# A change to a kernel

A Trainium2 kernel in raw Bass. Each change is traced through the code before it is run; then its result is given, and at the end why.

## The inputs

From the reference program:

~~~python
kernel_name = 'mk_xattn_ffn_d1_seqx_r2_80f759'
_drawn_inputs = setup_inputs
def setup_inputs(seed: int=0):
    np.random.seed(seed)
    _w = jnp.asarray
    def _rec_inputs():
        import jax
        import jax.numpy as jnp
        _rk = jax.random.key(seed)
        x = -0.000125 + 0.9999 * jax.random.normal(jax.random.fold_in(_rk, 1), (8, 100, 512), jnp.float32)
        _lenS = 100 - jax.random.randint(jax.random.fold_in(_rk, 7), (8,), 0, max(1, 100 // 4) + 1, jnp.int32)
        _lenS2 = 722 - jax.random.randint(jax.random.fold_in(_rk, 8), (8,), 0, max(1, 722 // 4) + 1, jnp.int32)
        _ctx_1024P = jax.random.normal(jax.random.fold_in(_rk, 11), (8, 16, 512), jnp.float32)
        _ctx_1024c = jax.random.dirichlet(jax.random.fold_in(_rk, 511), 0.3 * jnp.ones((16,), jnp.float32), (8, 722))
        _ctx_1024t = jnp.einsum('bsk,bkd->bsd', _ctx_1024c, _ctx_1024P)
        _ctx_1024t = _ctx_1024t * jax.lax.rsqrt(jnp.mean(jnp.square(_ctx_1024t)) + 1e-12) * 0.953939
        ctx_1024 = -1.78809e-06 + 0.0312453 * (_ctx_1024t + 0.3 * jax.random.normal(jax.random.fold_in(_rk, 611), (8, 722, 512), jnp.float32))
        return (x, ctx_1024)
    x, ctx_1024 = _rec_inputs()
    def _L0_xattn_setup():
        import jax, jax.numpy as jnp
        import numpy as np
        E, T, H, F = (16, 1024, 512, 2048)
        key = jax.random.key(seed)
        kx, k1, k2, k3 = jax.random.split(key, 4)
        s = 1.0 / np.sqrt(H)
        return {'x': jax.random.normal(kx, (E, T, H), dtype=jnp.float32), 'w1': jax.random.normal(k1, (E, F, H), dtype=jnp.float32) * s, 'v1': jax.random.normal(k2, (E, F, H), dtype=jnp.float32) * s, 'w2': jax.random.normal(k3, (E, F, H), dtype=jnp.float32) * s}
    _L0_xattn_all = _L0_xattn_setup()
    _L0_xattn_in = {k: v for k, v in _L0_xattn_all.items() if k in ()}
    del _L0_xattn_all
    def _L0_ffn_setup():
        import jax, jax.numpy as jnp
        import numpy as np
        B, S, D, F, E = (2, 1024, 512, 1024, 16)
        key = jax.random.key(seed)
        k = jax.random.split(key, 4)
        scale1 = float(np.sqrt(2.0 / D))
        scale2 = float(np.sqrt(2.0 / F))
        return {'h': jax.random.normal(k[0], (B, S, D), dtype=jnp.float32), 'router_w': jax.random.normal(k[1], (D, E), dtype=jnp.float32) * (1.0 / np.sqrt(D)), 'w1': jax.random.normal(k[2], (E, D, F), dtype=jnp.float32) * scale1, 'b1': jnp.zeros((E, F), dtype=jnp.float32), 'w2': jax.random.normal(k[3], (E, F, D), dtype=jnp.float32) * scale2, 'b2': jnp.zeros((E, D), dtype=jnp.float32)}
    _L0_ffn_all = _L0_ffn_setup()
    _L0_ffn_in = {k: v for k, v in _L0_ffn_all.items() if k in ('router_w', 'w1', 'b1', 'w2', 'b2')}
    del _L0_ffn_all
    return {'x': x, 'ctx_1024': ctx_1024, 'L0_ffn_router_w': _L0_ffn_in['router_w'], 'L0_ffn_w1': _L0_ffn_in['w1'], 'L0_ffn_b1': _L0_ffn_in['b1'], 'L0_ffn_w2': _L0_ffn_in['w2'], 'L0_ffn_b2': _L0_ffn_in['b2']}
def setup_inputs(seed=0):
    import zlib
    import numpy as np
    out = dict(_drawn_inputs(seed))
    spreads = {'L0_ffn_b1': (0.0, 0.416), 'L0_ffn_b2': (0.0, 0.407)}
    factors = {}
    for name, (base, spread) in spreads.items():
        noise = np.random.default_rng([zlib.crc32(name.encode()), seed]).standard_normal(out[name].shape)
        drawn = base * np.exp(spread * noise) if base else spread * noise
        out[name] = jnp.asarray(drawn.astype(out[name].dtype))
    for name, factor in factors.items():
        out[name] = (out[name] * factor).astype(out[name].dtype)
    return out
~~~

## The kernel

This version passes the check below. Parts that the changes do not touch are left out, as marked.

~~~python
from contextlib import ExitStack
import numpy as np
import concourse.bass as bass
from concourse import mybir
F32 = mybir.dt.float32
I32 = mybir.dt.int32
U32 = mybir.dt.uint32
ALU = mybir.AluOpType
ACT = mybir.ActivationFunctionType
AX = mybir.AxisListType
P = 128
NB, T, D, S = 8, 100, 512, 722
E, F = 16, 1024
TOK = NB * T
KD = D // P
KF = F // P
SC = -(-S // P)
CW = [min(P, S - P * c) for c in range(SC)]
HC = SC // 2
SA = HC * P
REST = CW[-1] // 16 * 16
U = 32
Q = P // U
DQ = D // Q
FQ = F // Q
CAP = TOK + U
PER = CAP // U
SLOTS = 4
HEAD_END = 5
MAXU = SLOTS + E - 1 + -(-(TOK - E + 1) // U)
BY_SP = 14
XW = DQ + 4
ROW = Q * XW
EPS = 1e-5
EARLY = (0, 0, 1, 1, 1, 2, 4, 3)
C_ID, C_NH = 0, P
C_ONE = P + 1
C_TRI = C_ONE + P
C_EM = C_TRI + T
C_PAD = C_EM + E
PADS = E // Q
C_OWN = C_PAD + PADS
C_UPTO = C_OWN + Q
C_LEAST = C_UPTO + E * E
C_MORE = C_LEAST + E
C_J = C_MORE + E
C_LEFT = C_J + 1
C_TOK = C_LEFT + E
C_SEL = C_TOK + NB * Q
C_ALL = C_SEL + P
# ... lines 51 to 61 left out
    head = np.arange(E) < SLOTS
# ... lines 63 to 69 left out
def build(nc, x, ctx_main, ctx_rest, ctxT_a, ctxT_b, router, w1, b1, w2, b2, consts, out):
    rows = nc.dram_tensor("rows", (E * CAP, ROW), F32).ap()
    out_q = out.rearrange("b t (q d) -> (b t q) d", q=Q)
    with ExitStack() as stack:
        def sb(name, shape, dt=F32):
            return stack.enter_context(nc.sbuf_tensor(name, shape, dt))
        def sem(name):
            return stack.enter_context(nc.semaphore(name))
        def sems(name, n):
            return [sem(f"{name}{i}") for i in range(n)]
# ... lines 80 to 84 left out
        area = sb("area", [P, 2 * (SC * D + KD * S)])
# ... lines 86 to 91 left out
        xnT = sb("xnT", [P, KD, T])
        hidT = sb("hidT", [P, SC, T])
        tT = sb("tT", [P, KD, T])
        row = sb("row", [T, 2, ROW])
        bn_x, ag_x, ve_x, rs_x = sb("bn_x", [T, 6]), sb("ag_x", [T, 2]), sb("ve_x", [T, 1]), sb("rs_x", [T, 1])
        bn_t, ag_t, ve_t, rs_t = sb("bn_t", [T, 6]), sb("ag_t", [T, 2]), sb("ve_t", [T, 1]), [
            row[:, i, :].rearrange("p (q d) -> p q d", q=Q)[:, :, DQ + 2] for i in range(2)]
        top_s = sb("top_s", [T, 1])
        top, cand, who, gate = sb("top", [T, 1]), sb("cand", [T, E]), sb("who", [T, 1]), sb("gate", [T, 1])
        hot, hot_sum = sb("hot", [T, E]), sb("hot_sum", [T, E])
        rank_tmp, rank = sb("rank_tmp", [T, E]), sb("rank", [T, 1])
        pos = [sb(f"pos{i}", [T, 1], U32) for i in range(2)]
        short = sb("short", [1, SLOTS])
        need, end_f = sb("need", [MAXU, E]), sb("end_f", [MAXU, E])
        done = sb("done", [MAXU, E])
        n_i, ends, starts = sb("n_i", [MAXU, E], I32), sb("ends", [1, E], I32), sb("starts", [1, E], I32)
        left, room = sb("left", [MAXU, E]), sb("room", [MAXU, E])
        unit_f, eof, colof = sb("unit_f", [MAXU, 2]), sb("eof", [1, MAXU], I32), sb("colof", [1, MAXU], I32)
        n_less = sb("n_less", [1, 2], I32)
        out_at = [sb(f"out_at{i}", [P, 1], U32) for i in range(2)]
        head = sb("head", [P, SLOTS, XW])
        warm = sb("warm", [1, 1])
        pad_of, pad_n = sb("pad_of", [P, PADS, Q])[:, :, :], sb("pad_n", [P, PADS])[:, :]
        nothing, pad_at = sb("nothing", [P, ROW]), sb("pad_at", [P, PADS], U32)
        used = 0
        def part(n):
            nonlocal used
            used += n
            return area[:, used - n:used]
        cur, curT = part(DQ), part(KD * U)
        h_pre, hT = part(KF * U), part(KF * U)
        y_out = part(2 * DQ).rearrange("p (r d) -> p r d", r=2)
        xr = part(MAXU * XW).rearrange("p (r d) -> p r d", r=MAXU)
        prefix = part(E * E)[0:MAXU, :].rearrange("p (e n) -> p e n", e=E)
        assert used <= 2 * (SC * D + KD * S)
        b2s = xs4[:, :, :].rearrange("p a d -> p (a d)").rearrange("p (e d) -> p e d", e=E)
        b2q = area[0:Q, 2 * (SC * D + KD * S) - E * DQ:]
        assert used + E * DQ <= 2 * (SC * D + KD * S) and E * DQ <= KD * S
        ident, neg_half = con[:, C_ID:C_ID + P], con[0:T, C_NH:C_NH + 1]
        ones_f = con[:, C_ONE:C_ONE + P]
        ones, tri = con[0:T, C_ONE:C_ONE + P], con[0:T, C_TRI:C_TRI + T]
# ... lines 133 to 138 left out
        sel = con[0:Q, C_SEL:C_SEL + P]
        bank = [stack.enter_context(nc.psum_tensor(f"bank{i}", [P, 512], F32)) for i in range(8)]
        p_xa, p_xb, p_xn, p_t, p_att, p_lg, p_rk, p_y = bank
        p_h, p_blk, p_b2 = p_xa, p_xn, (p_xb, p_att, p_t, p_xb)
        s_con0, s_zero = sem("s_con0"), sem("s_zero")
        s_ctxT = [sems(f"s_ctxT{i}_", 2) for i in range(2)]
        s_x, s_ctx = sems("s_x_in", 3), sems("s_ctx", 2)
        s_w1, s_w2 = ([sems(f"{n}_{i}_", 2) for i in range(SLOTS)] for n in ("s_w1", "s_w2"))
        s_b2, s_row = sem("s_b2"), sems("s_row", 2)
        s_unit4, s_near, s_mid, s_far, s_rest, s_blank = (
            sem(n) for n in ("s_unit4", "s_near", "s_mid", "s_far", "s_rest", "s_blank"))
        s_x1ps, s_tps, s_lgps = sems("s_x1ps", 2), sem("s_tps"), sem("s_lgps")
        s_xnps, s_att, s_rkps, s_cntps = sem("s_xnps"), sem("s_att"), sem("s_rkps"), sem("s_cntps")
        s_padv, s_pad_at, s_pad, s_nothing = sem("s_padv"), sem("s_pad_at"), sems("s_pad", PADS), sem("s_nothing")
# ... lines 153 to 156 left out
        s_bnt, s_agt, s_vet, s_rst = (sem(n) for n in ("s_bnt", "s_agt", "s_vet", "s_rst"))
        s_rsum, s_rwc, s_tops = sem("s_rsum"), sem("s_rwc"), sem("s_tops")
        s_x2, s_top, s_cand, s_who, s_hot = (sem(n) for n in ("s_x2", "s_top", "s_cand", "s_who", "s_hot"))
        s_mean, s_sum, s_rank, s_pos, s_gate = (
            sem(n) for n in ("s_mean", "s_sum", "s_rank", "s_pos", "s_gate"))
        s_tab, s_plan, s_eofps, s_eof, s_idx = (sem(n) for n in ("s_tab", "s_plan", "s_eofps", "s_eof", "s_idx"))
        s_pre, s_blk = sems("s_pre", SLOTS), sem("s_blk")
        s_conl, s_rw, s_b1 = sem("s_conl"), sem("s_rw"), sem("s_b1")
        s_empty, s_b2ps, s_b2v = sem("s_empty"), sem("s_b2ps"), sem("s_b2v")
# ... lines 166 to 168 left out
        s_done = sems("s_done", 2)
        s_apart_v, s_apart_p, s_apart_t = (sem(f"s_apart_{n}") for n in "vpt")
        block = stack.enter_context(nc.Block())
        def units(eng):
            return eng.value_load(ends[0:1, E - 1:E], min_val=SLOTS + E, max_val=MAXU)
        def load_unit(eng, j, signal):
            at = bass.ds(j, 1) if not isinstance(j, int) else slice(j, j + 1)
            col = eng.value_load(colof[0:1, at], min_val=0, max_val=E * PER - 1)
            eng.dma_start(xr[:, at, :].rearrange("p o d -> p (o d)"),
                          rows[bass.ds(col * U, U), :].rearrange("t (q d) -> q t d", q=Q)).then_inc(signal, 16)
        @block.sync
        def _(sp):
# ... lines 181 to 194 left out
            def load_weights(n):
                for _ in range(n):
                    load_half(*next(early_weights))
# ... lines 198 to 209 left out
            for b in range(NB):
# ... lines 211 to 213 left out
                        load_ctxT(b + 2, part)
                if b == 2:
                    sp.dma_start(b1s[:, :, :], b1).then_inc(s_b1, 16)
                load_weights(EARLY[b])
                if b + 2 < NB:
                    sp.wait_ge(s_att, b + 1)
                    load_ctx(b + 2)
                if b + 3 < NB:
                    sp.wait_ge(s_x2, b + 1)
                    load_x(b + 3)
                if b == NB - 1:
                    sp.wait_ge(s_x1ps[1], NB)
                    sp.dma_start(b2q.rearrange("q (e d) -> q e d", e=E),
                                 b2.rearrange("e (q d) -> q e d", q=Q)).then_inc(s_b2, 16)
            def apart():
                sp.sem_inc(s_apart_s, 1)
            load_weights(4 * SLOTS - sum(EARLY))
            sp.wait_ge(s_att, NB)
            for i in range(2):
                sp.wait_ge(s_row[i], 16 * (NB // 2))
            sp.wait_ge(s_pad[0], 16)
            sp.dma_start(xr[:, SLOTS, :], rows[U:2 * U, :].rearrange("t (q d) -> q t d", q=Q)).then_inc(s_unit4, 16)
            for i in range(1, PADS):
                sp.wait_ge(s_pad[i], 16)
            sp.wait_ge(s_eof, 2)
            with sp.Fori(SLOTS + 1, 8) as j:
                load_unit(sp, j, s_near)
            with sp.Fori(8, BY_SP) as j:
                load_unit(sp, j, s_mid)
            with sp.Fori(1, E // SLOTS) as g:
                for s in range(SLOTS):
                    before = sp.value_load(ends[0:1, bass.ds(SLOTS * g + (s - SLOTS), 1)],
# ... lines 246 to 255 left out
        def _(pe):
# ... lines 257 to 260 left out
            def transpose_x2(b):
                pe.wait_ge(s_x2, b + 1)
                for q in range(Q):
                    last = nc.tensor.transpose(p_t[:, T * q:T * q + T], row[:, b % 2, XW * q:XW * q + DQ],
                                               ident[0:T, 0:T])
                last.then_inc(s_tps, 1)
            def x1_products(b, part):
# ... lines 268 to 349 left out
            def transpose_tokens(j):
                pe.wait_ge(s_next, j + 1)
                pe.sem_inc(s_apart_t, 1)
                nc.tensor.transpose(p_blk[:, 0:P], cur, ident).then_inc(s_blk, 1)
            def spread_b2(i):
                nc.tensor.matmul(p_b2[i][:, :], sel, b2q[:, D * i:D * i + D], start=True, stop=True).then_inc(s_b2ps, 1)
            pe.sem_inc(s_y, 1)
            transpose_tokens(0)
            transpose_x2(NB - 1)
            first_layer(0, 0, 16)
            transpose_tokens(1)
            logits(NB - 1)
            pe.wait_ge(s_b2, 16)
            spread_b2(0)
            ranks(NB - 1)
            nc.tensor.matmul(p_lg[:, 0:E], ones, hot_sum[:, :], start=True, stop=False)
            nc.tensor.matmul(p_lg[:, 0:E], ones, hot[:, :], start=False, stop=True).then_inc(s_cntps, 1)
# ... lines 367 to 374 left out
            last.then_inc(s_eofps, 1)
            transpose_tokens(3)
            second_layer(1, 1, 16)
            spread_b2(1)
            first_layer(3, 3, 16)
            spread_b2(2)
            second_layer(2, 2, 16)
            pe.wait_ge(s_b2v, 1)
            spread_b2(3)
            transpose_tokens(4)
            pe.wait_ge(s_plan, 1)
            with pe.Fori(0, E // SLOTS) as g:
# ... lines 387 to 403 left out
        def _(act):
# ... lines 405 to 416 left out
            act.sem_inc(s_act, 1)
            act.wait_ge(s_nothing, 2)
            act.dma_start(rows.rearrange("(e n) d -> n e d", e=E)[0:U, 0:SLOTS, :],
                          nothing[0:U, :].unsqueeze(1).to_broadcast([U, SLOTS, ROW])).then_inc(s_empty, 16)
            copy_rows(p_xn, xnT, s_xnps, s_xnT, 0)
            for b in range(NB):
                gelu(b, 0)
# ... lines 424 to 432 left out
            def gelu_unit(j):
                act.wait_ge(s_y, j + 1)
                act.wait_ge(s_hb, j + 1)
                nc.scalar.activation(hT, h_pre, ACT.Gelu).then_inc(s_act, 1)
            nc.scalar.activation(warm[:, :], con[0:1, 0:1], ACT.Gelu)
            for j in range(3):
                gelu_unit(j)
            act.wait_ge(s_eof, 2)
            for i in range(2):
                act.wait_ge(s_row[i], 16 * (NB // 2))
            for i in range(PADS):
                act.wait_ge(s_pad[i], 16)
            act.wait_ge(s_blank, 1)
            for j in range(BY_SP, BY_SP + 2):
                load_unit(act, j, s_far)
            n = units(act)
            rest = act.value_load(n_less[0:1, 1:2], min_val=SLOTS + E - BY_SP - 3, max_val=MAXU - BY_SP - 3)
            threes = act.snap(rest // 3)
            with act.Fori(0, threes) as i:
                gelu_unit(i + 3)
                for k in range(3):
                    load_unit(act, 3 * i + (BY_SP + 2 + k), s_rest)
            with act.Fori(3 * threes + (BY_SP + 2), n) as j:
                load_unit(act, j, s_rest)
            with act.Fori(threes + 3, n) as j:
                gelu_unit(j)
        @block.vector
        def _(dve):
            def apart():
                dve.sem_inc(s_apart_v, 1)
# ... lines 463 to 479 left out
                nc.vector.tensor_tensor(h, h, (p_xa, p_xb)[part][:, 0:HC * T], ALU.mult).then_inc(s_hidT[part], 1)
            def residual(b):
                dve.wait_ge(s_att, b + 1)
                if b > 1:
                    dve.wait_ge(s_row[b % 2], 16 * (b // 2))
                quarters = row[:, b % 2, :].rearrange("p (q d) -> p q d", q=Q)
                xs = quarters[:, :, 0:DQ]
                nc.vector.tensor_tensor(xs, xin[:, b % 3, :].rearrange("p (q d) -> p q d", q=Q),
                                        p_att[0:T, :].rearrange("p (q d) -> p q d", q=Q), ALU.add).then_inc(s_x2, 1)
            def x2_moments(b):
                quarters = row[:, b % 2, :].rearrange("p (q d) -> p q d", q=Q)
                xs = quarters[:, :, 0:DQ]
                dve.wait_ge(s_x2, b + 1)
                moments(b, xs, bn_t, ag_t, ve_t, s_bnt, s_agt, s_vet)
                nc.vector.tensor_copy(quarters[:, :, DQ + 1], ag_t[:, 0:1].to_broadcast([T, Q])).then_inc(s_mean, 1)
            def route(b):
# ... lines 496 to 504 left out
                dve.wait_ge(s_who, b + 1)
                nc.vector.tensor_scalar(hot[:, :], e_low, who[:, 0:1], None, ALU.is_equal).then_inc(s_hot, 1)
                dve.wait_ge(s_rst, b + 1)
                nc.vector.tensor_scalar(top_s[:, :], top[:, :], rs_t[b % 2][:, 0:1], None, ALU.mult).then_inc(s_tops, 1)
            def place(b):
                dve.wait_ge(s_rkps, b + 1)
                nc.vector.tensor_tensor_reduce(rank_tmp[:, :], p_rk[0:T, 0:E], hot[:, :], 1.0, 0.0,
                                               ALU.mult, ALU.add, rank[:, :]).then_inc(s_rank, 1)
                if b + 1 < NB:
                    nc.vector.tensor_tensor(hot_sum[:, :], hot_sum[:, :], hot[:, :], ALU.add).then_inc(s_sum, 1)
                dve.wait_ge(s_tanh, b + 1)
                gates = row[:, b % 2, :].rearrange("p (q d) -> p q d", q=Q)[:, :, DQ]
                nc.vector.tensor_scalar(gates, gate[:, 0:1].to_broadcast([T, Q]), 0.5, 0.5, ALU.mult, ALU.add
                                        ).then_inc(s_gate, 1)
                dve.wait_ge(s_rank, b + 1)
                nc.vector.tensor_scalar(pos[b % 2][:, :], rank[:, :], who[:, 0:1], float(E * CAP), ALU.add, ALU.add
                                        ).then_inc(s_pos, 1)
            def end_head():
                dve.wait_ge(s_headps, 1)
# ... lines 524 to 578 left out
            def plan():
                nc.vector.tensor_scalar(ends[:, :], end_f[0:1, :], float(SLOTS), None, ALU.add)
                nc.vector.scalar_tensor_tensor(out=starts[:, :], in0=end_f[0:1, :], scalar=float(SLOTS), in1=n_i[0:1, :],
                                               op0=ALU.add, op1=ALU.subtract)
                nc.vector.tensor_scalar(n_less[:, 0:1], end_f[0:1, E - 1:E], float(SLOTS - BY_SP - 2), None, ALU.add)
                nc.vector.tensor_scalar(n_less[:, 1:2], end_f[0:1, E - 1:E], float(SLOTS - BY_SP - 3), None, ALU.add
                                        ).then_inc(s_plan, 1)
            def unit_tables():
                dve.wait_ge(s_eofps, 1)
                nc.vector.tensor_scalar(colof[:, :], p_rk[0:1, 64:64 + MAXU], 0.0, float(E * PER - 1), ALU.max, ALU.min
                                        ).then_inc(s_eof, 1)
                nc.vector.tensor_copy(eof[:, :], p_rk[0:1, 0:MAXU]).then_inc(s_eof, 1)
            def b2_copy(i):
                dve.wait_ge(s_b2ps, i + 1)
                nc.vector.tensor_copy(b2s[:, Q * i:Q * i + Q, :].rearrange("p e d -> p (e d)"), p_b2[i][:, :]
                                      ).then_inc(s_b2v, 1)
            def place_of(j):
                at = slice(j, j + 1) if isinstance(j, int) else bass.ds(j, 1)
                return (head if isinstance(j, int) and j < SLOTS else xr)[:, at, :].rearrange("p o d -> p (o d)")
            def expert_of(j):
                if isinstance(j, int) and j < SLOTS:
                    return slice(j, j + 1)
                at = slice(j, j + 1) if isinstance(j, int) else bass.ds(j, 1)
                return bass.ds(dve.value_load(eof[0:1, at], min_val=0, max_val=E - 1), 1)
            def next_tokens(j):
                if isinstance(j, int) and j <= SLOTS:
                    dve.wait_ge(s_pre[j] if j < SLOTS else s_unit4, 16)
                if not (isinstance(j, int) and j == 0):
                    apart()
                    dve.wait_ge(s_blk, j)
# ... lines 609 to 612 left out
            def tokens(j):
                dve.wait_ge(s_blk, j + 1)
                nc.vector.tensor_copy(curT, p_blk[:, 0:P]).then_inc(s_cur, 1)
            def hidden_units(j):
                dve.wait_ge(s_act, j + 1)
                dve.wait_ge(s_hp, j + 1)
                nc.vector.transpose(h_pre, p_h[:, 0:FQ]).then_inc(s_hT, 1)
# ... lines 620 to 651 left out
            route(NB - 1)
            place(NB - 1)
            pads()
            b2_copy(0)
            units_of()
            hidden_units(1)
            tokens(2)
# ... lines 659 to 668 left out
            residual_bias(1, expert_of(1))
            finish(1, 1)
            residual_bias(2, expert_of(2))
            b2_copy(1)
            next_tokens(4)
            hidden_units(3)
            dve.wait_ge(s_xnps, NB)
            b2_copy(2)
            tokens(4)
            hidden_bias(3, expert_of(3))
            dve.wait_ge(s_near, 16 * (7 - SLOTS))
            next_tokens(5)
            residual_bias(3, expert_of(3))
            finish(2, 0)
            b2_copy(3)
            dve.wait_ge(s_eof, 2)
            dve.wait_ge(s_b2v, len(p_b2))
            rest = dve.value_load(n_less[0:1, 0:1], min_val=SLOTS + E - BY_SP - 2, max_val=MAXU - BY_SP - 2)
            last = rest + BY_SP
            def unit(j):
                e = expert_of(j)
                hidden_units(j)
                tokens(j + 1)
                hidden_bias(j, e)
                next_tokens(j + 2)
                residual_bias(j, e)
                finish(j - 1, (j + 1) % 2 if isinstance(j, int) else dve.snap((j + 1) % 2))
            for j in range(SLOTS, 6):
                unit(j)
            dve.wait_ge(s_mid, 16 * (BY_SP - 8))
            with dve.Fori(6, BY_SP - 2) as j:
                unit(j)
            dve.wait_ge(s_far, 32)
            with dve.Fori(BY_SP - 2, BY_SP) as j:
                unit(j)
            dve.wait_ge(s_rest, 16 * rest)
            apart()
            with dve.Fori(BY_SP, last) as j:
                unit(j)
            e = expert_of(last)
            hidden_units(last)
            tokens(last + 1)
            hidden_bias(last, e)
            dve.sem_inc(s_next, 1)
            residual_bias(last, e)
            finish(rest + (BY_SP - 1), dve.snap((last + 1) % 2))
            e = expert_of(last + 1)
            hidden_units(last + 1)
            hidden_bias(last + 1, e)
# ... lines 718 to 723 left out
        def _(pool):
            def apart():
                pool.sem_inc(s_apart_p, 1)
            def inverse_root(b, ve, rs, s_ve, s_rs):
                pool.wait_ge(s_ve, b + 1)
                nc.gpsimd.tensor_tensor(rs, ve, neg_half.to_broadcast(list(rs.shape)), ALU.pow).then_inc(s_rs, 1)
            def scatter_rows(b):
                if b > 1:
                    pool.wait_ge(s_row[b % 2], 16 * (b // 2))
                nc.gpsimd.tensor_copy(row[:, b % 2, :].rearrange("p (q d) -> p q d", q=Q)[:, :, DQ + 3].bitcast(U32),
                                      out_rows[:, Q * b:Q * b + Q]).then_inc(s_idx, 1)
                pool.wait_ge(s_idx, b + 1)
                pool.wait_ge(s_x2, b + 1)
                pool.wait_ge(s_mean, b + 1)
                pool.wait_ge(s_gate, b + 1)
                pool.wait_ge(s_pos, b + 1)
                nc.gpsimd.indirect_dma_start(rows, bass.IndirectOffsetOnAxis(ap=pos[b % 2][:, :], axis=0),
                                             row[:, b % 2, :], None, bounds_check=last_row, oob_is_err=False
                                             ).then_inc(s_row[b % 2], 16)
            last_row, last_out = pool.to_reg(E * CAP - 1), pool.to_reg(Q * TOK - 1)
            pool.sem_inc(s_y_free, 2)
            pool.wait_ge(s_con0, 16)
            inverse_root(0, ve_x[:, :], rs_x[:, :], s_vex, s_rsx)
            nc.gpsimd.memset(nothing[:, :], 0.0).then_inc(s_nothing, 1)
            pool.wait_ge(s_nothing, 1)
            nc.gpsimd.memset(nothing[:, :].rearrange("p (q d) -> p q d", q=Q)[:, :, DQ + 3].bitcast(U32), Q * TOK
                             ).then_inc(s_nothing, 1)
            pool.wait_ge(s_conl, 16)
            pool.wait_ge(s_empty, 16)
            for b in range(NB):
                if b + 1 < NB:
                    inverse_root(b + 1, ve_x[:, :], rs_x[:, :], s_vex, s_rsx)
                if b == HEAD_END + 1:
                    for i in range(2):
                        pool.wait_ge(s_row[i], 16 * ((HEAD_END + 1 - i) // 2))
                        apart()
                    for e in range(SLOTS):
                        pool.dma_start(head[:, e, :], rows[CAP * e:CAP * e + U, :].rearrange("t (q d) -> q t d", q=Q)
                                       ).then_inc(s_pre[e], 16)
                if b > 0:
                    scatter_rows(b - 1)
                inverse_root(b, ve_t[:, 0:1].to_broadcast([T, Q]), rs_t[b % 2], s_vet, s_rst)
            scatter_rows(NB - 1)
            pool.wait_ge(s_pad_at, 1)
            for i in range(PADS):
                apart()
                nc.gpsimd.indirect_dma_start(rows, bass.IndirectOffsetOnAxis(ap=pad_at[:, i:i + 1], axis=0),
                                             nothing[:, :], None, bounds_check=last_row, oob_is_err=False
                                             ).then_inc(s_pad[i], 16)
            pool.wait_ge(s_att, NB)
            nc.gpsimd.memset(xr[:, SLOTS + E:, DQ + 3].bitcast(U32), Q * TOK).then_inc(s_blank, 1)
            def scatter_unit(j, r, before):
                at = slice(j, j + 1) if isinstance(j, int) else bass.ds(j, 1)
                mine = head if isinstance(j, int) and j < SLOTS else xr
# ... lines 778 to 787 left out
                nc.gpsimd.indirect_dma_start(out_q, bass.IndirectOffsetOnAxis(ap=out_at[r][:, :], axis=0),
                                             y_out[:, r, :], None, bounds_check=last_out, oob_is_err=False
                                             ).then_inc(s_done[r], 16)
            for j in range(SLOTS):
                scatter_unit(j, j % 2, 16 * (j // 2) if j > 1 else None)
            pool.wait_ge(s_plan, 1)
            pairs = pool.snap((units(pool) + 1) // 2)
            with pool.Fori(SLOTS // 2, pairs) as i:
                for r in range(2):
                    scatter_unit(2 * i + r, r, 16 * i)
            for r in range(2):
                pool.wait_ge(s_done[r], 16 * pairs)
                apart()
def kernel(x, ctx_1024, L0_ffn_router_w, L0_ffn_w1, L0_ffn_b1, L0_ffn_w2, L0_ffn_b2):
    import concourse.bacc as bacc
# ... lines 803 to 821 left out
    args = [nc.dram_tensor(f"in_{n}", a.shape, mybir.dt.from_np(a.dtype), kind="ExternalInput").ap()
            for n, a in arrays.items()]
    out = nc.dram_tensor("out", (NB, T, D), F32, kind="ExternalOutput").ap()
# ... lines 825 to 828 left out
~~~

## The check

Each version is built for the chip and then run in the instruction-level simulator with its race detector on. The run must end, and the outputs must be finite and agree with the reference within bounds. A version can fail by a data race, a semaphore race, a deadlock, NaN or inf, wrong values, a read of memory that it has not written, or a refusal by the build. The simulator fills memory that was never written with NaN and refuses most reads of bytes that still belong to an earlier tile.

## Change 1, to the kernel above

~~~diff
--- before.py
+++ after.py
@@ -28,11 +28,13 @@
 SLOTS = 4
 HEAD_END = 5
 MAXU = SLOTS + E - 1 + -(-(TOK - E + 1) // U)
-BY_SP = 14
+OWN = 8
+NEAR = 12
+RB = 3
 XW = DQ + 4
 ROW = Q * XW
 EPS = 1e-5
-EARLY = (0, 0, 1, 1, 1, 2, 4, 3)
+EARLY = (0, 0, 1, 1, 1, 2, 4, 7)
 C_ID, C_NH = 0, P
 C_ONE = P + 1
 C_TRI = C_ONE + P
@@ -92,27 +94,28 @@
         xnT = sb("xnT", [P, KD, T])
         hidT = sb("hidT", [P, SC, T])
         tT = sb("tT", [P, KD, T])
-        row = sb("row", [T, 2, ROW])
+        row = sb("row", [T, RB, ROW])
         bn_x, ag_x, ve_x, rs_x = sb("bn_x", [T, 6]), sb("ag_x", [T, 2]), sb("ve_x", [T, 1]), sb("rs_x", [T, 1])
         bn_t, ag_t, ve_t, rs_t = sb("bn_t", [T, 6]), sb("ag_t", [T, 2]), sb("ve_t", [T, 1]), [
-            row[:, i, :].rearrange("p (q d) -> p q d", q=Q)[:, :, DQ + 2] for i in range(2)]
+            row[:, i, :].rearrange("p (q d) -> p q d", q=Q)[:, :, DQ + 2] for i in range(RB)]
         top_s = sb("top_s", [T, 1])
         top, cand, who, gate = sb("top", [T, 1]), sb("cand", [T, E]), sb("who", [T, 1]), sb("gate", [T, 1])
         hot, hot_sum = sb("hot", [T, E]), sb("hot_sum", [T, E])
         rank_tmp, rank = sb("rank_tmp", [T, E]), sb("rank", [T, 1])
-        pos = [sb(f"pos{i}", [T, 1], U32) for i in range(2)]
+        pos = [sb(f"pos{i}", [T, 1], U32) for i in range(RB)]
         short = sb("short", [1, SLOTS])
         need, end_f = sb("need", [MAXU, E]), sb("end_f", [MAXU, E])
         done = sb("done", [MAXU, E])
         n_i, ends, starts = sb("n_i", [MAXU, E], I32), sb("ends", [1, E], I32), sb("starts", [1, E], I32)
         left, room = sb("left", [MAXU, E]), sb("room", [MAXU, E])
         unit_f, eof, colof = sb("unit_f", [MAXU, 2]), sb("eof", [1, MAXU], I32), sb("colof", [1, MAXU], I32)
-        n_less = sb("n_less", [1, 2], I32)
+        n_less = sb("n_less", [1, 1], I32)
         out_at = [sb(f"out_at{i}", [P, 1], U32) for i in range(2)]
         head = sb("head", [P, SLOTS, XW])
+        no_rows = head[:, :, :].rearrange("p r d -> p (r d)")
         warm = sb("warm", [1, 1])
         pad_of, pad_n = sb("pad_of", [P, PADS, Q])[:, :, :], sb("pad_n", [P, PADS])[:, :]
-        nothing, pad_at = sb("nothing", [P, ROW]), sb("pad_at", [P, PADS], U32)
+        pad_at = sb("pad_at", [P, PADS], U32)
         used = 0
         def part(n):
             nonlocal used
@@ -122,11 +125,11 @@
         h_pre, hT = part(KF * U), part(KF * U)
         y_out = part(2 * DQ).rearrange("p (r d) -> p r d", r=2)
         xr = part(MAXU * XW).rearrange("p (r d) -> p r d", r=MAXU)
+        nothing = part(ROW)
         prefix = part(E * E)[0:MAXU, :].rearrange("p (e n) -> p e n", e=E)
         assert used <= 2 * (SC * D + KD * S)
         b2s = xs4[:, :, :].rearrange("p a d -> p (a d)").rearrange("p (e d) -> p e d", e=E)
-        b2q = area[0:Q, 2 * (SC * D + KD * S) - E * DQ:]
-        assert used + E * DQ <= 2 * (SC * D + KD * S) and E * DQ <= KD * S
+        b2q = sb("b2q", [Q, SLOTS, DQ])
         ident, neg_half = con[:, C_ID:C_ID + P], con[0:T, C_NH:C_NH + 1]
         ones_f = con[:, C_ONE:C_ONE + P]
         ones, tri = con[0:T, C_ONE:C_ONE + P], con[0:T, C_TRI:C_TRI + T]
@@ -139,14 +142,13 @@
         sel = con[0:Q, C_SEL:C_SEL + P]
         bank = [stack.enter_context(nc.psum_tensor(f"bank{i}", [P, 512], F32)) for i in range(8)]
         p_xa, p_xb, p_xn, p_t, p_att, p_lg, p_rk, p_y = bank
-        p_h, p_blk, p_b2 = p_xa, p_xn, (p_xb, p_att, p_t, p_xb)
+        p_h, p_blk = p_xa, p_xn
         s_con0, s_zero = sem("s_con0"), sem("s_zero")
         s_ctxT = [sems(f"s_ctxT{i}_", 2) for i in range(2)]
         s_x, s_ctx = sems("s_x_in", 3), sems("s_ctx", 2)
         s_w1, s_w2 = ([sems(f"{n}_{i}_", 2) for i in range(SLOTS)] for n in ("s_w1", "s_w2"))
-        s_b2, s_row = sem("s_b2"), sems("s_row", 2)
-        s_unit4, s_near, s_mid, s_far, s_rest, s_blank = (
-            sem(n) for n in ("s_unit4", "s_near", "s_mid", "s_far", "s_rest", "s_blank"))
+        s_b2, s_b2_rest, s_row = sem("s_b2"), sem("s_b2_rest"), sems("s_row", RB)
+        s_own, s_ld, s_land, s_blank = sems("s_own", OWN - SLOTS), sem("s_ld"), sem("s_land"), sem("s_blank")
         s_x1ps, s_tps, s_lgps = sems("s_x1ps", 2), sem("s_tps"), sem("s_lgps")
         s_xnps, s_att, s_rkps, s_cntps = sem("s_xnps"), sem("s_att"), sem("s_rkps"), sem("s_cntps")
         s_padv, s_pad_at, s_pad, s_nothing = sem("s_padv"), sem("s_pad_at"), sems("s_pad", PADS), sem("s_nothing")
@@ -214,6 +216,7 @@
                         load_ctxT(b + 2, part)
                 if b == 2:
                     sp.dma_start(b1s[:, :, :], b1).then_inc(s_b1, 16)
+                    sp.dma_start(b2q[:, :, :], b2[0:SLOTS].rearrange("e (q d) -> q e d", q=Q)).then_inc(s_b2, 16)
                 load_weights(EARLY[b])
                 if b + 2 < NB:
                     sp.wait_ge(s_att, b + 1)
@@ -221,25 +224,17 @@
                 if b + 3 < NB:
                     sp.wait_ge(s_x2, b + 1)
                     load_x(b + 3)
-                if b == NB - 1:
-                    sp.wait_ge(s_x1ps[1], NB)
-                    sp.dma_start(b2q.rearrange("q (e d) -> q e d", e=E),
-                                 b2.rearrange("e (q d) -> q e d", q=Q)).then_inc(s_b2, 16)
-            def apart():
-                sp.sem_inc(s_apart_s, 1)
-            load_weights(4 * SLOTS - sum(EARLY))
             sp.wait_ge(s_att, NB)
-            for i in range(2):
-                sp.wait_ge(s_row[i], 16 * (NB // 2))
+            for i in range(RB):
+                sp.wait_ge(s_row[i], 16 * len(range(i, NB, RB)))
             sp.wait_ge(s_pad[0], 16)
-            sp.dma_start(xr[:, SLOTS, :], rows[U:2 * U, :].rearrange("t (q d) -> q t d", q=Q)).then_inc(s_unit4, 16)
-            for i in range(1, PADS):
-                sp.wait_ge(s_pad[i], 16)
-            sp.wait_ge(s_eof, 2)
-            with sp.Fori(SLOTS + 1, 8) as j:
-                load_unit(sp, j, s_near)
-            with sp.Fori(8, BY_SP) as j:
-                load_unit(sp, j, s_mid)
+            sp.dma_start(xr[:, SLOTS, :], rows[U:2 * U, :].rearrange("t (q d) -> q t d", q=Q)).then_inc(s_own[0], 16)
+            sp.wait_ge(s_x2, NB)
+            sp.wait_ge(s_xnps, NB)
+            for q in range(Q):
+                sp.dma_start(b2s[U * q:U * q + U, SLOTS:, :],
+                             b2[SLOTS:, DQ * q:DQ * q + DQ].unsqueeze(0).to_broadcast([U, E - SLOTS, DQ])
+                             ).then_inc(s_b2_rest, 16)
             with sp.Fori(1, E // SLOTS) as g:
                 for s in range(SLOTS):
                     before = sp.value_load(ends[0:1, bass.ds(SLOTS * g + (s - SLOTS), 1)],
@@ -261,7 +256,7 @@
             def transpose_x2(b):
                 pe.wait_ge(s_x2, b + 1)
                 for q in range(Q):
-                    last = nc.tensor.transpose(p_t[:, T * q:T * q + T], row[:, b % 2, XW * q:XW * q + DQ],
+                    last = nc.tensor.transpose(p_t[:, T * q:T * q + T], row[:, b % RB, XW * q:XW * q + DQ],
                                                ident[0:T, 0:T])
                 last.then_inc(s_tps, 1)
             def x1_products(b, part):
@@ -351,8 +346,6 @@
                 pe.wait_ge(s_next, j + 1)
                 pe.sem_inc(s_apart_t, 1)
                 nc.tensor.transpose(p_blk[:, 0:P], cur, ident).then_inc(s_blk, 1)
-            def spread_b2(i):
-                nc.tensor.matmul(p_b2[i][:, :], sel, b2q[:, D * i:D * i + D], start=True, stop=True).then_inc(s_b2ps, 1)
             pe.sem_inc(s_y, 1)
             transpose_tokens(0)
             transpose_x2(NB - 1)
@@ -360,7 +353,8 @@
             transpose_tokens(1)
             logits(NB - 1)
             pe.wait_ge(s_b2, 16)
-            spread_b2(0)
+            nc.tensor.matmul(p_xb[:, :], sel, b2q[:, :, :].rearrange("q e d -> q (e d)"), start=True, stop=True
+                             ).then_inc(s_b2ps, 1)
             ranks(NB - 1)
             nc.tensor.matmul(p_lg[:, 0:E], ones, hot_sum[:, :], start=True, stop=False)
             nc.tensor.matmul(p_lg[:, 0:E], ones, hot[:, :], start=False, stop=True).then_inc(s_cntps, 1)
@@ -375,12 +369,8 @@
             last.then_inc(s_eofps, 1)
             transpose_tokens(3)
             second_layer(1, 1, 16)
-            spread_b2(1)
             first_layer(3, 3, 16)
-            spread_b2(2)
             second_layer(2, 2, 16)
-            pe.wait_ge(s_b2v, 1)
-            spread_b2(3)
             transpose_tokens(4)
             pe.wait_ge(s_plan, 1)
             with pe.Fori(0, E // SLOTS) as g:
@@ -417,7 +407,7 @@
             act.sem_inc(s_act, 1)
             act.wait_ge(s_nothing, 2)
             act.dma_start(rows.rearrange("(e n) d -> n e d", e=E)[0:U, 0:SLOTS, :],
-                          nothing[0:U, :].unsqueeze(1).to_broadcast([U, SLOTS, ROW])).then_inc(s_empty, 16)
+                          no_rows[0:U, :].unsqueeze(1).to_broadcast([U, SLOTS, ROW])).then_inc(s_empty, 16)
             copy_rows(p_xn, xnT, s_xnps, s_xnT, 0)
             for b in range(NB):
                 gelu(b, 0)
@@ -437,24 +427,9 @@
             nc.scalar.activation(warm[:, :], con[0:1, 0:1], ACT.Gelu)
             for j in range(3):
                 gelu_unit(j)
-            act.wait_ge(s_eof, 2)
-            for i in range(2):
-                act.wait_ge(s_row[i], 16 * (NB // 2))
-            for i in range(PADS):
-                act.wait_ge(s_pad[i], 16)
-            act.wait_ge(s_blank, 1)
-            for j in range(BY_SP, BY_SP + 2):
-                load_unit(act, j, s_far)
+            act.wait_ge(s_plan, 1)
             n = units(act)
-            rest = act.value_load(n_less[0:1, 1:2], min_val=SLOTS + E - BY_SP - 3, max_val=MAXU - BY_SP - 3)
-            threes = act.snap(rest // 3)
-            with act.Fori(0, threes) as i:
-                gelu_unit(i + 3)
-                for k in range(3):
-                    load_unit(act, 3 * i + (BY_SP + 2 + k), s_rest)
-            with act.Fori(3 * threes + (BY_SP + 2), n) as j:
-                load_unit(act, j, s_rest)
-            with act.Fori(threes + 3, n) as j:
+            with act.Fori(3, n) as j:
                 gelu_unit(j)
         @block.vector
         def _(dve):
@@ -480,14 +455,14 @@
                 nc.vector.tensor_tensor(h, h, (p_xa, p_xb)[part][:, 0:HC * T], ALU.mult).then_inc(s_hidT[part], 1)
             def residual(b):
                 dve.wait_ge(s_att, b + 1)
-                if b > 1:
-                    dve.wait_ge(s_row[b % 2], 16 * (b // 2))
-                quarters = row[:, b % 2, :].rearrange("p (q d) -> p q d", q=Q)
+                if b >= RB:
+                    dve.wait_ge(s_row[b % RB], 16 * (b // RB))
+                quarters = row[:, b % RB, :].rearrange("p (q d) -> p q d", q=Q)
                 xs = quarters[:, :, 0:DQ]
                 nc.vector.tensor_tensor(xs, xin[:, b % 3, :].rearrange("p (q d) -> p q d", q=Q),
                                         p_att[0:T, :].rearrange("p (q d) -> p q d", q=Q), ALU.add).then_inc(s_x2, 1)
             def x2_moments(b):
-                quarters = row[:, b % 2, :].rearrange("p (q d) -> p q d", q=Q)
+                quarters = row[:, b % RB, :].rearrange("p (q d) -> p q d", q=Q)
                 xs = quarters[:, :, 0:DQ]
                 dve.wait_ge(s_x2, b + 1)
                 moments(b, xs, bn_t, ag_t, ve_t, s_bnt, s_agt, s_vet)
@@ -505,7 +480,7 @@
                 dve.wait_ge(s_who, b + 1)
                 nc.vector.tensor_scalar(hot[:, :], e_low, who[:, 0:1], None, ALU.is_equal).then_inc(s_hot, 1)
                 dve.wait_ge(s_rst, b + 1)
-                nc.vector.tensor_scalar(top_s[:, :], top[:, :], rs_t[b % 2][:, 0:1], None, ALU.mult).then_inc(s_tops, 1)
+                nc.vector.tensor_scalar(top_s[:, :], top[:, :], rs_t[b % RB][:, 0:1], None, ALU.mult).then_inc(s_tops, 1)
             def place(b):
                 dve.wait_ge(s_rkps, b + 1)
                 nc.vector.tensor_tensor_reduce(rank_tmp[:, :], p_rk[0:T, 0:E], hot[:, :], 1.0, 0.0,
@@ -513,11 +488,11 @@
                 if b + 1 < NB:
                     nc.vector.tensor_tensor(hot_sum[:, :], hot_sum[:, :], hot[:, :], ALU.add).then_inc(s_sum, 1)
                 dve.wait_ge(s_tanh, b + 1)
-                gates = row[:, b % 2, :].rearrange("p (q d) -> p q d", q=Q)[:, :, DQ]
+                gates = row[:, b % RB, :].rearrange("p (q d) -> p q d", q=Q)[:, :, DQ]
                 nc.vector.tensor_scalar(gates, gate[:, 0:1].to_broadcast([T, Q]), 0.5, 0.5, ALU.mult, ALU.add
                                         ).then_inc(s_gate, 1)
                 dve.wait_ge(s_rank, b + 1)
-                nc.vector.tensor_scalar(pos[b % 2][:, :], rank[:, :], who[:, 0:1], float(E * CAP), ALU.add, ALU.add
+                nc.vector.tensor_scalar(pos[b % RB][:, :], rank[:, :], who[:, 0:1], float(E * CAP), ALU.add, ALU.add
                                         ).then_inc(s_pos, 1)
             def end_head():
                 dve.wait_ge(s_headps, 1)
@@ -580,18 +555,16 @@
                 nc.vector.tensor_scalar(ends[:, :], end_f[0:1, :], float(SLOTS), None, ALU.add)
                 nc.vector.scalar_tensor_tensor(out=starts[:, :], in0=end_f[0:1, :], scalar=float(SLOTS), in1=n_i[0:1, :],
                                                op0=ALU.add, op1=ALU.subtract)
-                nc.vector.tensor_scalar(n_less[:, 0:1], end_f[0:1, E - 1:E], float(SLOTS - BY_SP - 2), None, ALU.add)
-                nc.vector.tensor_scalar(n_less[:, 1:2], end_f[0:1, E - 1:E], float(SLOTS - BY_SP - 3), None, ALU.add
+                nc.vector.tensor_scalar(n_less[:, :], end_f[0:1, E - 1:E], float(SLOTS - NEAR - 1), None, ALU.add
                                         ).then_inc(s_plan, 1)
             def unit_tables():
                 dve.wait_ge(s_eofps, 1)
                 nc.vector.tensor_scalar(colof[:, :], p_rk[0:1, 64:64 + MAXU], 0.0, float(E * PER - 1), ALU.max, ALU.min
                                         ).then_inc(s_eof, 1)
                 nc.vector.tensor_copy(eof[:, :], p_rk[0:1, 0:MAXU]).then_inc(s_eof, 1)
-            def b2_copy(i):
-                dve.wait_ge(s_b2ps, i + 1)
-                nc.vector.tensor_copy(b2s[:, Q * i:Q * i + Q, :].rearrange("p e d -> p (e d)"), p_b2[i][:, :]
-                                      ).then_inc(s_b2v, 1)
+            def b2_copy():
+                dve.wait_ge(s_b2ps, 1)
+                nc.vector.tensor_copy(b2s[:, 0:SLOTS, :].rearrange("p e d -> p (e d)"), p_xb[:, :]).then_inc(s_b2v, 1)
             def place_of(j):
                 at = slice(j, j + 1) if isinstance(j, int) else bass.ds(j, 1)
                 return (head if isinstance(j, int) and j < SLOTS else xr)[:, at, :].rearrange("p o d -> p (o d)")
@@ -601,8 +574,10 @@
                 at = slice(j, j + 1) if isinstance(j, int) else bass.ds(j, 1)
                 return bass.ds(dve.value_load(eof[0:1, at], min_val=0, max_val=E - 1), 1)
             def next_tokens(j):
-                if isinstance(j, int) and j <= SLOTS:
-                    dve.wait_ge(s_pre[j] if j < SLOTS else s_unit4, 16)
+                if isinstance(j, int):
+                    dve.wait_ge(s_pre[j] if j < SLOTS else s_own[j - SLOTS], 16)
+                else:
+                    dve.wait_ge(s_land, j + 1)
                 if not (isinstance(j, int) and j == 0):
                     apart()
                     dve.wait_ge(s_blk, j)
@@ -652,7 +627,7 @@
             route(NB - 1)
             place(NB - 1)
             pads()
-            b2_copy(0)
+            b2_copy()
             units_of()
             hidden_units(1)
             tokens(2)
@@ -669,22 +644,17 @@
             residual_bias(1, expert_of(1))
             finish(1, 1)
             residual_bias(2, expert_of(2))
-            b2_copy(1)
             next_tokens(4)
             hidden_units(3)
-            dve.wait_ge(s_xnps, NB)
-            b2_copy(2)
             tokens(4)
             hidden_bias(3, expert_of(3))
-            dve.wait_ge(s_near, 16 * (7 - SLOTS))
             next_tokens(5)
             residual_bias(3, expert_of(3))
             finish(2, 0)
-            b2_copy(3)
             dve.wait_ge(s_eof, 2)
-            dve.wait_ge(s_b2v, len(p_b2))
-            rest = dve.value_load(n_less[0:1, 0:1], min_val=SLOTS + E - BY_SP - 2, max_val=MAXU - BY_SP - 2)
-            last = rest + BY_SP
+            dve.wait_ge(s_b2_rest, 16 * Q)
+            less = dve.value_load(n_less[0:1, 0:1], min_val=SLOTS + E - NEAR - 1, max_val=MAXU - NEAR - 1)
+            last = less + (NEAR - 1)
             def unit(j):
                 e = expert_of(j)
                 hidden_units(j)
@@ -693,17 +663,9 @@
                 next_tokens(j + 2)
                 residual_bias(j, e)
                 finish(j - 1, (j + 1) % 2 if isinstance(j, int) else dve.snap((j + 1) % 2))
-            for j in range(SLOTS, 6):
+            for j in range(SLOTS, OWN - 2):
                 unit(j)
-            dve.wait_ge(s_mid, 16 * (BY_SP - 8))
-            with dve.Fori(6, BY_SP - 2) as j:
-                unit(j)
-            dve.wait_ge(s_far, 32)
-            with dve.Fori(BY_SP - 2, BY_SP) as j:
-                unit(j)
-            dve.wait_ge(s_rest, 16 * rest)
-            apart()
-            with dve.Fori(BY_SP, last) as j:
+            with dve.Fori(OWN - 2, last) as j:
                 unit(j)
             e = expert_of(last)
             hidden_units(last)
@@ -711,7 +673,7 @@
             hidden_bias(last, e)
             dve.sem_inc(s_next, 1)
             residual_bias(last, e)
-            finish(rest + (BY_SP - 1), dve.snap((last + 1) % 2))
+            finish(less + (NEAR - 2), dve.snap((last + 1) % 2))
             e = expert_of(last + 1)
             hidden_units(last + 1)
             hidden_bias(last + 1, e)
@@ -728,50 +690,54 @@
                 pool.wait_ge(s_ve, b + 1)
                 nc.gpsimd.tensor_tensor(rs, ve, neg_half.to_broadcast(list(rs.shape)), ALU.pow).then_inc(s_rs, 1)
             def scatter_rows(b):
-                if b > 1:
-                    pool.wait_ge(s_row[b % 2], 16 * (b // 2))
-                nc.gpsimd.tensor_copy(row[:, b % 2, :].rearrange("p (q d) -> p q d", q=Q)[:, :, DQ + 3].bitcast(U32),
+                if b >= RB:
+                    pool.wait_ge(s_row[b % RB], 16 * (b // RB))
+                nc.gpsimd.tensor_copy(row[:, b % RB, :].rearrange("p (q d) -> p q d", q=Q)[:, :, DQ + 3].bitcast(U32),
                                       out_rows[:, Q * b:Q * b + Q]).then_inc(s_idx, 1)
                 pool.wait_ge(s_idx, b + 1)
                 pool.wait_ge(s_x2, b + 1)
                 pool.wait_ge(s_mean, b + 1)
                 pool.wait_ge(s_gate, b + 1)
                 pool.wait_ge(s_pos, b + 1)
-                nc.gpsimd.indirect_dma_start(rows, bass.IndirectOffsetOnAxis(ap=pos[b % 2][:, :], axis=0),
-                                             row[:, b % 2, :], None, bounds_check=last_row, oob_is_err=False
-                                             ).then_inc(s_row[b % 2], 16)
+                nc.gpsimd.indirect_dma_start(rows, bass.IndirectOffsetOnAxis(ap=pos[b % RB][:, :], axis=0),
+                                             row[:, b % RB, :], None, bounds_check=last_row, oob_is_err=False
+                                             ).then_inc(s_row[b % RB], 16)
             last_row, last_out = pool.to_reg(E * CAP - 1), pool.to_reg(Q * TOK - 1)
             pool.sem_inc(s_y_free, 2)
+            pool.sem_inc(s_land, OWN)
             pool.wait_ge(s_con0, 16)
             inverse_root(0, ve_x[:, :], rs_x[:, :], s_vex, s_rsx)
-            nc.gpsimd.memset(nothing[:, :], 0.0).then_inc(s_nothing, 1)
-            pool.wait_ge(s_nothing, 1)
-            nc.gpsimd.memset(nothing[:, :].rearrange("p (q d) -> p q d", q=Q)[:, :, DQ + 3].bitcast(U32), Q * TOK
-                             ).then_inc(s_nothing, 1)
+            def blank(dst, done, base):
+                nc.gpsimd.memset(dst, 0.0).then_inc(done, 1)
+                pool.wait_ge(done, base + 1)
+                nc.gpsimd.memset(dst.rearrange("p (q d) -> p q d", q=Q)[:, :, DQ + 3].bitcast(U32), Q * TOK).then_inc(done, 1)
+            blank(no_rows, s_nothing, 0)
             pool.wait_ge(s_conl, 16)
             pool.wait_ge(s_empty, 16)
             for b in range(NB):
                 if b + 1 < NB:
                     inverse_root(b + 1, ve_x[:, :], rs_x[:, :], s_vex, s_rsx)
                 if b == HEAD_END + 1:
-                    for i in range(2):
-                        pool.wait_ge(s_row[i], 16 * ((HEAD_END + 1 - i) // 2))
+                    for i in range(RB):
+                        pool.wait_ge(s_row[i], 16 * len(range(i, HEAD_END, RB)))
                         apart()
                     for e in range(SLOTS):
                         pool.dma_start(head[:, e, :], rows[CAP * e:CAP * e + U, :].rearrange("t (q d) -> q t d", q=Q)
                                        ).then_inc(s_pre[e], 16)
                 if b > 0:
                     scatter_rows(b - 1)
-                inverse_root(b, ve_t[:, 0:1].to_broadcast([T, Q]), rs_t[b % 2], s_vet, s_rst)
+                inverse_root(b, ve_t[:, 0:1].to_broadcast([T, Q]), rs_t[b % RB], s_vet, s_rst)
+            pool.wait_ge(s_att, NB)
+            blank(nothing, s_nothing, 2)
+            nc.gpsimd.memset(xr[:, SLOTS + E:, DQ + 3].bitcast(U32), Q * TOK).then_inc(s_blank, 1)
             scatter_rows(NB - 1)
+            pool.wait_ge(s_nothing, 4)
             pool.wait_ge(s_pad_at, 1)
             for i in range(PADS):
                 apart()
                 nc.gpsimd.indirect_dma_start(rows, bass.IndirectOffsetOnAxis(ap=pad_at[:, i:i + 1], axis=0),
                                              nothing[:, :], None, bounds_check=last_row, oob_is_err=False
                                              ).then_inc(s_pad[i], 16)
-            pool.wait_ge(s_att, NB)
-            nc.gpsimd.memset(xr[:, SLOTS + E:, DQ + 3].bitcast(U32), Q * TOK).then_inc(s_blank, 1)
             def scatter_unit(j, r, before):
                 at = slice(j, j + 1) if isinstance(j, int) else bass.ds(j, 1)
                 mine = head if isinstance(j, int) and j < SLOTS else xr
@@ -788,15 +754,45 @@
                 nc.gpsimd.indirect_dma_start(out_q, bass.IndirectOffsetOnAxis(ap=out_at[r][:, :], axis=0),
                                              y_out[:, r, :], None, bounds_check=last_out, oob_is_err=False
                                              ).then_inc(s_done[r], 16)
-            for j in range(SLOTS):
-                scatter_unit(j, j % 2, 16 * (j // 2) if j > 1 else None)
-            pool.wait_ge(s_plan, 1)
-            pairs = pool.snap((units(pool) + 1) // 2)
-            with pool.Fori(SLOTS // 2, pairs) as i:
+            scatter_unit(0, 0, None)
+            pool.wait_ge(s_blank, 1)
+            for i in range(RB):
+                pool.wait_ge(s_row[i], 16 * len(range(i, NB, RB)))
+                apart()
+            pool.wait_ge(s_pad[0], 16)
+            apart()
+            pool.wait_ge(s_eof, 2)
+            for j in range(SLOTS + 1, OWN):
+                load_unit(pool, j, s_own[j - SLOTS])
+            scatter_unit(1, 1, None)
+            for i in range(1, PADS):
+                pool.wait_ge(s_pad[i], 16)
+                apart()
+            for j in range(2, SLOTS):
+                for k in range(2):
+                    load_unit(pool, OWN + 2 * (j - 2) + k, s_ld)
+                scatter_unit(j, j % 2, 16 * (j // 2))
+                pool.wait_ge(s_ld, 32 * (j - 1))
+                pool.sem_inc(s_land, 2)
+            n = units(pool)
+            less = pool.value_load(n_less[0:1, 0:1], min_val=SLOTS + E - NEAR - 1, max_val=MAXU - NEAR - 1)
+            loading, pairs = pool.snap(less // 4), pool.snap((less + (NEAR - 2)) // 2)
+            with pool.Fori(0, loading) as i:
                 for r in range(2):
-                    scatter_unit(2 * i + r, r, 16 * i)
+                    for k in range(2):
+                        load_unit(pool, 4 * i + (NEAR + 2 * r + k), s_ld)
+                    scatter_unit(2 * i + (SLOTS + r), r, 16 * i + 32)
+                    pool.wait_ge(s_ld, 64 * i + (16 * (NEAR - OWN) + 32 * r + 32))
+                    pool.sem_inc(s_land, 2)
+            with pool.Fori(4 * loading + NEAR, n) as j:
+                load_unit(pool, j, s_ld)
+            pool.wait_ge(s_ld, 16 * less + 16 * (NEAR + 1 - OWN))
+            pool.sem_inc(s_land, 4)
+            with pool.Fori(loading, pairs) as i:
+                for r in range(2):
+                    scatter_unit(2 * i + (SLOTS + r), r, 16 * i + 32)
             for r in range(2):
-                pool.wait_ge(s_done[r], 16 * pairs)
+                pool.wait_ge(s_done[r], 16 * pairs + 32)
                 apart()
 def kernel(x, ctx_1024, L0_ffn_router_w, L0_ffn_w1, L0_ffn_b1, L0_ffn_w2, L0_ffn_b2):
     import concourse.bacc as bacc
~~~

### Trace

1. Hunks in order.
- Constants: `BY_SP` goes; `OWN = 8`, `NEAR = 12`, `RB = 3` arrive; EARLY ends in 7.
- Buffers: `row`, `pos`, `rs_t` get three slots; `n_less` becomes [1,1]; `no_rows` is a view of `head`; `nothing` moves into `area`; `b2q` becomes its own [4,4,128] tensor.
- PSUM and semaphores: `p_b2` goes; `s_b2_rest`, three `s_row`, four `s_own`, `s_ld`, `s_land` come in; `s_unit4`, `s_near`, `s_mid`, `s_far`, `s_rest` go.
- SP: `b2q` loads at b == 2; the trailing weight load, the pads 1 to 3 waits, `sp.wait_ge(s_eof, 2)` and the unit loads go; four broadcast DMAs into `b2s[:, SLOTS:]` come in.
- PE: one b2 matmul into `p_xb`; the other three go.
- ACT: reads `no_rows`; unit loads go; waits `s_plan`.
- DVE: modulo RB; one `b2_copy`; `next_tokens` waits `s_own` or `s_land`; loops merge.
- Pool: `blank`, new order of the tail, all loads of units from 5 up.

2. Weights. The old EARLY sum is 12, and 16 - 12 = 4 loads followed. The new sum is 0+0+1+1+1+2+4+7 = 16, so all halves are still issued. The body of `load_half` is left out.

3. Three row slots. `residual(3)` waits `s_row[0] >= 16`, meaning scatter 0 is complete; `residual(7)` waits `s_row[1] >= 32`, meaning scatters 1 and 4. At pool b == 6, scatters 0..4 have been issued. `len(range(i, 5, 3))` gives 2, 2, 1, total 5. The final waits give 3, 3, 2, total 8. The counts agree, and each demands the full total issued on its semaphore.

4. Is `no_rows` the right size, and free? ROW is 4*132 = 528, and SLOTS*XW is 528. Pool writes it, ACT waits `s_nothing >= 2`, and the head loads come after `pool.wait_ge(s_empty, 16)`, so the DMA has finished reading. The second blank takes the semaphore to 3 and 4, and pool waits 4 before the pad scatters.

5. Does `nothing` in `area` collide? MAXU = 4+15+25 = 44. The parts are 128+128+256+256+256+5808+528+256 = 7616 floats of 11920. Its writes follow `pool.wait_ge(s_att, NB)`, the same point that frees `xr`. `nothing` and `prefix` are disjoint slices. Can the earlier `s_att` wait block pool? x-normalisation 7 needs `inverse_root(7)`, issued at b = 6, so it does not.

6. Unit counts. `less` = n - 13, `last` = less + 11 = n - 2, as before (rest 16 less than n, plus 14). The finish in the diff is at less + 10 = n - 3. For n = 20, less = 7, loading = 1, pairs = 17//2 = 8, scattering units 4..19. For n = 21, pairs = 9 and unit 21 is the blank one, as (21+1)//2 = 11 pairs gave before. The final `s_done` is 16*pairs + 32, two earlier scatters per side.

7. `s_ld` and `s_land`. j = 2 loads 8, 9 and waits 32, then land is 10; j = 3 loads 10, 11, waits 64, land 12. In the loop at i = 0, r = 0 units 12, 13 load and the wait is 96 for six loads; r = 1 waits 128 for eight. With n = 20 the tail loads 16..19, twelve in all, and waits 112 + 80 = 192. Land ends at 16 + 4 = 20, and `next_tokens(19)` needs 20. With n = 44, less = 31, loading = 7, the tail loads 40..43, and land reaches 40 + 4 = 44. Every wait asks for all issued increments, so one shared semaphore is sound here.

8. Can pool and DVE block each other? `finish(u)` comes in unit(u+1), after `next_tokens(u+3)`, which needs land u + 4. For u = 4 + 2i + r, land is already 12 + 4i + 2r, at least 8 + 2i + r. Units 5, 6, 7 are loaded before scatters 1 to 3. No cycle shows in the printed lines.

9. Do units 5..7 need pads 1 to 3? Minimum n is SLOTS + E, so each expert owns at least one unit past the head; units 4..7 therefore lie in experts 0..3, and with PADS = E // Q pad 0 appears to be their group. `pads` is left out, so the mapping is only indicated. Units from 8 load after all pad waits.

10. b2. 16*128 = 2048 floats equal the four 512-float slices of `xs4`. The broadcast DMAs follow `s_x2 >= 8` and `s_xnps >= 8`; DVE waits 64 = 16*Q before any unit beyond the head. The head experts use slices 0..3 from `b2_copy`. The matmul writes 512 fp32 columns, exactly one bank, contracting over 4 partitions.

11. SP's `apart` is removed. It incremented `s_apart_s`, while the printed creation makes only v, p, t; a call would already have failed unless a left-out line creates it. The left-out SP body shows no edit, so no finding arises.

12. Who now orders SP's read of `ends`? The next SP statements after the b2 DMAs are `with sp.Fori(1, E // SLOTS) as g:` and `before = sp.value_load(ends[0:1, bass.ds(SLOTS * g + (s - SLOTS), 1)]`. At g = 1, s = 0 that reads `ends[0]`; at g = 3, s = 3 it reads `ends[11]`. The writer is DVE in `plan`: `nc.vector.tensor_scalar(ends[:, :], end_f[0:1, :], ...)`, signalled by `s_plan`. The old SP passed `sp.wait_ge(s_eof, 2)` first, and eof follows the plan's tables. That wait is deleted and no `s_plan` wait replaces it.

13. Might another remaining wait imply the plan? SP waits `s_att` 8, all `s_row`, `s_pad[0]` 16, `s_x2` 8, `s_xnps` 8. The latest is `s_pad[0]`, whose chain runs through `s_pad_at`, produced by `pads()`. On DVE, `pads()` precedes `b2_copy()`, `units_of()` and so the counts behind `ends`. Nothing there waits for the plan. The DMAs SP issues do not hold its sequencer until DVE is done. The Trainium skill's big picture page states that engines run in parallel and are synchronised only through semaphores. The sixteen-unit weight reload uses this value, so the read is live. Left-out lines 246 to 255 come after the first value_load and cannot order it.

14. The other readers: PE and ACT wait `s_plan`; pool waits `s_eof >= 2` before `units(pool)`. Only SP lost its edge.

15. Weighing. Row slots, counts, and land arithmetic hold. The certain fault is the unordered pair: DVE writes `ends`, SP reads `ends`. It exists on every schedule. If SP arrives early it may instead meet unwritten bytes or take a bad count and hang, but the race detector should name the pair. The forecast is a data race on `ends`.

Verdict before the run: it fails with a data race (chance of passing: 9 in 100).

### Result

The version read memory that it had not written, or went out of bounds.

~~~text
RuntimeError: Attempt to read data for sbuf tensor ends (id: 42) accessed memory that's uninitialized
~~~

## Trying a fix

Steps 12 and 13 found this fault. `ends (id: 42)` in the message is the [1, E] table that SP reads at `ends[0]`; with `sp.wait_ge(s_eof, 2)` deleted, nothing holds that read behind `plan`. A repair needs one SP wait on `s_plan` before the loop.

~~~diff
--- before.py
+++ after.py
@@ -236,4 +236,5 @@
                              b2[SLOTS:, DQ * q:DQ * q + DQ].unsqueeze(0).to_broadcast([U, E - SLOTS, DQ])
                              ).then_inc(s_b2_rest, 16)
+            sp.wait_ge(s_plan, 1)
             with sp.Fori(1, E // SLOTS) as g:
                 for s in range(SLOTS):
~~~

The wait puts every SP load from `ends` after the signal that PE and ACT already use, and `plan` needs none of the reloaded weights, so no cycle arises. The broadcast loads into `b2s` stay ahead of the wait. The remaining risk is a fault that the early stop hid, in the moved `nothing` buffer, the `s_land` counts or the b2 loads; the counts add up, so a pass is likelier than not. Chance of passing: 77 in 100.

The patched version passed the check.

The run confirms that one wait on SP, with the rest of change 1 kept, is enough for this check; the patched version was not run on a chip. The patch cures the fault and takes back no load or buffer move. It only holds SP's weight-reload loop until `plan` is done. The deleted `sp.wait_ge(s_eof, 2)`, put back before the loop, is another place to mend; no run tested it in this version, and it rests on `plan` coming before `unit_tables` on DVE, in lines left out.

## Why change 1 failed

The deciding rule is in the Trainium skill's big picture page: engines run in parallel and synchronise only through semaphores. Before the change `sp.wait_ge(s_eof, 2)` stood between SP and its first read of the table, and in that version SP had it for its unit loads as well.

A chip could be harmed too: where SP reads before DVE has written, it takes whatever bytes lie there into its weight-reload control (not run).

The trace in hindsight. Steps 12 and 13 reach the real place; the wrong turn is step 15, "the race detector should name the pair". It put uninitialized bytes second, "if SP arrives early", without asking which access comes first. The printed code points to the read: `ends` has one printed writer, in `plan`, so any read ahead of it meets memory never written. The latest event that SP waits for is `s_pad[0]`, fed by `pads()`, and when `pads()` is done DVE still has `b2_copy()`, `units_of()` and unit work to issue. The call of `plan()` is in lines left out, so its place after these is inferred. The run stopped at the read itself, before a later write could form a pair.

Step 13's "sixteen-unit weight reload" has a wrong number: `sp.Fori(1, E // SLOTS)` with `range(SLOTS)` makes 3 times 4, or twelve, reads of `ends`, at indices 0 to 11. These recounted sums hold: 7616 of 11920 floats, MAXU 44, 192 on `s_ld` for n = 20, and `s_land` at 20 and 44.

To carry over. When a change removes an engine's waits along with its loads, check what else on that engine they ordered. If the value still read has a single writer that comes late, expect an uninitialized read rather than a reported race.
